# Per-batch store of the last pair's normalised rows, with named constants for the last item and the x load groups

A Trainium2 kernel in raw Bass, reviewed for correctness before it was run.

## The reference

~~~python
import numpy as np
import jax
import jax.numpy as jnp
def _softmax(x, axis=-1):
    return jax.nn.softmax(x, axis=axis)
def _gelu(x):
    return jax.nn.gelu(x, approximate=True)
def _silu(x):
    return jax.nn.silu(x)
def _sigmoid(x):
    return jax.nn.sigmoid(x)
def _layernorm(x, axis=-1, eps=1e-05):
    m = jnp.mean(x, axis=axis, keepdims=True)
    v = jnp.var(x, axis=axis, keepdims=True)
    return (x - m) / jnp.sqrt(v + eps)
def _scatter_add(tgt, idx, src, axis=0):
    return tgt.at[idx].add(src)
def _segment_sum(src, seg, n):
    return jax.ops.segment_sum(src, seg, n)
kernel_name = 'mk_xattn_ffn_d1_seqx_r4_4ec89c'
def setup_inputs(seed: int=0):
    np.random.seed(seed)
    _w = jnp.asarray
    def _rec_inputs():
        import jax
        import jax.numpy as jnp
        _rk = jax.random.key(seed)
        x = 7.22e-05 + 1 * jax.random.normal(jax.random.fold_in(_rk, 1), (16, 128, 256), jnp.float32)
        _lenS = 128 - jax.random.randint(jax.random.fold_in(_rk, 7), (16,), 0, max(1, 128 // 4) + 1, jnp.int32)
        _lenS2 = 128 - jax.random.randint(jax.random.fold_in(_rk, 8), (16,), 0, max(1, 128 // 4) + 1, jnp.int32)
        _ctx_1024P = jax.random.normal(jax.random.fold_in(_rk, 11), (16, 16, 256), jnp.float32)
        _ctx_1024c = jax.random.dirichlet(jax.random.fold_in(_rk, 511), 0.3 * jnp.ones((16,), jnp.float32), (16, 128))
        _ctx_1024t = jnp.einsum('bsk,bkd->bsd', _ctx_1024c, _ctx_1024P)
        _ctx_1024t = _ctx_1024t * jax.lax.rsqrt(jnp.mean(jnp.square(_ctx_1024t)) + 1e-12) * 0.953939
        ctx_1024 = 0.00191187 + 0.999416 * (_ctx_1024t + 0.3 * jax.random.normal(jax.random.fold_in(_rk, 611), (16, 128, 256), jnp.float32))
        return (x, ctx_1024)
    x, ctx_1024 = _rec_inputs()
    def _L0_xattn_setup():
        import jax, jax.numpy as jnp
        import numpy as np
        EPS = 1e-06
        def _rmsnorm(x, w, eps=EPS):
            x32 = x.astype(jnp.float32)
            var = jnp.mean(x32 * x32, axis=-1, keepdims=True)
            return (x32 * jax.lax.rsqrt(var + eps)).astype(x.dtype) * w
        key = jax.random.key(seed)
        ks = jax.random.split(key, 6)
        B, S, K, H = (4, 512, 64, 256)
        return {'hidden_states': jax.random.normal(ks[0], (B, S, H), jnp.float32), 'memory_state': jax.random.normal(ks[1], (B, K, H), jnp.float32), 'q_w': jax.random.normal(ks[2], (H, H), jnp.float32) * (1.0 / np.sqrt(H)), 'k_w': jax.random.normal(ks[3], (H, H), jnp.float32) * (1.0 / np.sqrt(H)), 'norm_w': jnp.ones((H,), jnp.float32), 'gate_w': jax.random.normal(ks[4], (H, H), jnp.float32) * 0.02, 'gate_b': jnp.zeros((H,), jnp.float32)}
    _L0_xattn_all = _L0_xattn_setup()
    _L0_xattn_in = {k: v for k, v in _L0_xattn_all.items() if k in ('q_w', 'k_w', 'norm_w', 'gate_w', 'gate_b')}
    del _L0_xattn_all
    def _L0_ffn_setup():
        import jax, jax.numpy as jnp
        import numpy as np
        S, B, D, E, C, FF = (512, 4, 256, 8, 512, 1024)
        N = S * B
        key = jax.random.key(seed)
        ks = jax.random.split(key, 7)
        return {'hidden_states': jax.random.normal(ks[0], (S, B, D), dtype=jnp.float32), 'combine_weights': jax.random.uniform(ks[1], (N, E), dtype=jnp.float32), 'top_idx': jax.random.randint(ks[2], (C, E), 0, N, dtype=jnp.int64), 'W1': jax.random.normal(ks[3], (E, D, FF), dtype=jnp.float32) * (1.0 / np.sqrt(D)), 'b1': jnp.zeros((E, FF), dtype=jnp.float32), 'W2': jax.random.normal(ks[4], (E, FF, D), dtype=jnp.float32) * (1.0 / np.sqrt(FF)), 'b2': jnp.zeros((E, D), dtype=jnp.float32)}
    _L0_ffn_all = _L0_ffn_setup()
    _L0_ffn_in = {k: v for k, v in _L0_ffn_all.items() if k in ('combine_weights', 'top_idx', 'W1', 'b1', 'W2', 'b2')}
    del _L0_ffn_all
    return {'x': x, 'ctx_1024': ctx_1024, 'L0_xattn_q_w': _L0_xattn_in['q_w'], 'L0_xattn_k_w': _L0_xattn_in['k_w'], 'L0_xattn_norm_w': _L0_xattn_in['norm_w'], 'L0_xattn_gate_w': _L0_xattn_in['gate_w'], 'L0_xattn_gate_b': _L0_xattn_in['gate_b'], 'L0_ffn_combine_weights': _L0_ffn_in['combine_weights'], 'L0_ffn_top_idx': _L0_ffn_in['top_idx'], 'L0_ffn_W1': _L0_ffn_in['W1'], 'L0_ffn_b1': _L0_ffn_in['b1'], 'L0_ffn_W2': _L0_ffn_in['W2'], 'L0_ffn_b2': _L0_ffn_in['b2']}
def reference(x, ctx_1024, L0_xattn_q_w, L0_xattn_k_w, L0_xattn_norm_w, L0_xattn_gate_w, L0_xattn_gate_b, L0_ffn_combine_weights, L0_ffn_top_idx, L0_ffn_W1, L0_ffn_b1, L0_ffn_W2, L0_ffn_b2):
    import jax
    import jax.numpy as jnp
    def _L0_xattn_ref(hidden_states, memory_state, q_w, k_w, norm_w, gate_w, gate_b):
        import jax, jax.numpy as jnp
        import numpy as np
        EPS = 1e-06
        def _rmsnorm(x, w, eps=EPS):
            x32 = x.astype(jnp.float32)
            var = jnp.mean(x32 * x32, axis=-1, keepdims=True)
            return (x32 * jax.lax.rsqrt(var + eps)).astype(x.dtype) * w
        B, S, H = hidden_states.shape
        K = memory_state.shape[1]
        scale = 1.0 / np.sqrt(H)
        normed = _rmsnorm(hidden_states, norm_w)
        v_pool = jnp.concatenate([normed, memory_state], axis=1)
        q = jnp.einsum('bsh,oh->bso', normed, q_w)
        k = jnp.einsum('bth,oh->bto', v_pool, k_w)
        logits = jnp.einsum('bsd,btd->bst', q, k) * scale
        local = jnp.tril(jnp.ones((S, S), bool))
        mask = jnp.concatenate([local, jnp.ones((S, K), bool)], axis=1)
        logits = jnp.where(mask[None], logits, -jnp.inf)
        attn = jax.nn.softmax(logits, axis=-1)
        h_tilde = jnp.einsum('bst,bth->bsh', attn, v_pool)
        alpha = jax.nn.sigmoid(jnp.einsum('bsh,oh->bso', hidden_states, gate_w) + gate_b)
        return (1.0 - alpha) * hidden_states + alpha * h_tilde
    def _L0_ffn_ref(hidden_states, combine_weights, top_idx, W1, b1, W2, b2):
        import jax, jax.numpy as jnp
        import numpy as np
        S, B, D, E, C, FF = (512, 4, 256, 8, 512, 1024)
        N = S * B
        s, b, d = hidden_states.shape
        x = hidden_states.reshape(-1, d)
        tok = top_idx.T
        gathered = x[tok]
        h = jax.nn.gelu(jnp.einsum('ecd,edf->ecf', gathered, W1) + b1[:, None, :])
        out_e = jnp.einsum('ecf,efd->ecd', h, W2) + b2[:, None, :]
        e_ids = jnp.arange(tok.shape[0])[:, None]
        w = combine_weights[tok, e_ids]
        weighted = (out_e * w[..., None]).reshape(-1, d)
        out = jnp.zeros_like(x).at[tok.reshape(-1)].add(weighted)
        return out.reshape(s, b, d)
    x = x + _L0_xattn_ref(_layernorm(x, axis=-1), ctx_1024, L0_xattn_q_w, L0_xattn_k_w, L0_xattn_norm_w, L0_xattn_gate_w, L0_xattn_gate_b)
    x = x + _L0_ffn_ref(_layernorm(x, axis=-1), L0_ffn_combine_weights, L0_ffn_top_idx, L0_ffn_W1, L0_ffn_b1, L0_ffn_W2, L0_ffn_b2)
    return x
_drawn_inputs = setup_inputs
def setup_inputs(seed=0):
    import zlib
    import numpy as np
    out = dict(_drawn_inputs(seed))
    spreads = {'L0_xattn_norm_w': (1.0, 0.6),
     'L0_xattn_gate_b': (0.0, 0.47),
     'L0_ffn_b1': (0.0, 0.1),
     'L0_ffn_b2': (0.0, 0.1)}
    factors = {}
    for name, (base, spread) in spreads.items():
        noise = np.random.default_rng([zlib.crc32(name.encode()), seed]).standard_normal(out[name].shape)
        drawn = base * np.exp(spread * noise) if base else spread * noise
        out[name] = jnp.asarray(drawn.astype(out[name].dtype))
    for name, factor in factors.items():
        out[name] = (out[name] * factor).astype(out[name].dtype)
    return out
~~~

## The kernel before

This version passed the check below.

Parts that the change does not touch are left out, as marked.

~~~python
import concourse.bass as bass
from concourse import mybir
from contextlib import ExitStack
def build_xattn_moe(nc, x_in, ctx_in, q_w, k_w, norm_w, gate_w, gate_b, comb_w, top_idx, W1, b1, W2, b2, out):
    F32, F32R, BF16, I32, U32 = (mybir.dt.float32, mybir.dt.float32r, mybir.dt.bfloat16,
                                 mybir.dt.int32, mybir.dt.uint32)
    ALU, ACT = mybir.AluOpType, mybir.ActivationFunctionType
    ds = bass.ds
    P = 128
    NB, S, H = x_in.shape
    N = NB * S
    KH = H // P
    NPAIR = NB // 2
    SCALE = float(H) ** -0.5
    C, NE = top_idx.shape
    FF = W1.shape[2]
    NF = FF // P
    NT = C // P
    ROW = H + NE
    LN_EPS, RMS_EPS = 1e-5, 1e-6
    PIECE = 512
    W1C = KH * FF
    WC = W1C + NF * H
    IDX_PARTS = 8
    NCH = 4
    CH = WC // NCH
    DUP = 1024.0
    SKIP = 4096.0
    MASKED = -1e30
    ctx = ExitStack()
    with ctx:
        def sb(name, shape, dt=F32):
            return ctx.enter_context(nc.sbuf_tensor(name, shape, dt))
        def sem(name):
            return ctx.enter_context(nc.semaphore(name))
        rows_dram = nc.dram_tensor("token_rows", [N, ROW], F32, kind="Internal").ap()
        ident = sb("ident", [P, P])
        causal = sb("causal", [P, 2 * S])
        norm_w_bc = sb("norm_w_bc", [P, 2 * H])
        norm_wT = sb("norm_wT", [P, KH])
        gate_b_bc = sb("gate_b_bc", [P, H])
        M_hi = sb("M_hi", [P, KH, H], F32R)
        M_lo = sb("M_lo", [P, KH, H], F32R)
        gateT_hi = sb("gateT_hi", [P, KH, H], F32R)
        gateT_lo = sb("gateT_lo", [P, KH, H], F32R)
        bias_rows = sb("bias_rows", [NE * NF, P])
        biasT = sb("biasT", [P, NE * NF])
        setup_or_probs = sb("setup_or_probs", [P, 3, KH * H])
        wts = setup_or_probs[:, :, :].rearrange("p n (k h) -> p n k h", k=KH)
        gate_t = setup_or_probs[:, 0, :]
        probs = setup_or_probs[:, 1, :].rearrange("p (b c) -> p b c", b=2)
        probsT = setup_or_probs[:, 2, :].rearrange("p (b j c) -> p b j c", b=2, j=2)
        x_all = sb("x_all", [P, NB * H])
        idx_all = sb("idx_all", [P, NT, NE], I32)
        idx_f = sb("idx_f", [P, NT * NE])
        idx_rows = sb("idx_rows", [P, C * NE], I32)
        x3 = x_all[:, :].rearrange("p (b h) -> p b h", h=H)
        bn6 = sb("bn6", [P, NB, 6])
        mv = sb("mv", [P, NB, 2])
        pow_in = sb("pow_in", [P, 2, NB])
        pow_out = sb("pow_out", [P, 2, NB])
        half_neg = sb("half_neg", [P, 2, NB])
        rms_t = sb("rms_t", [P, NB])
        rms = sb("rms", [P, NB])
        h = sb("h", [P, 2, 2, H])
        hn_cnat = sb("hn_cnat", [P, 2, 2 * 2 * H])
# ... lines 67 to 75 left out
        x2 = sb("x2", [P, 2, 2, H])
        xn2 = sb("xn2", [P, 2, 2, H])
        mx = sb("mx", [P, 2])
        neg_mx = sb("neg_mx", [P, 2])
# ... lines 80 to 106 left out
        banks = [ctx.enter_context(nc.psum_tensor(f"bank{i}", [P, 512], F32)) for i in range(8)]
# ... lines 108 to 171 left out
        shift_rdy = sem("x2_shift_ready")
        xn_rdy = sem("xn2_ready")
        x2_out = [sem(f"x2_stored{s}") for s in range(2)]
        xn_out = [sem(f"xn2_stored{s}") for s in range(2)]
        whi_rdy = sem("w_hi_ready")
        wlo0_rdy = sem("expert0_w_lo_ready")
# ... lines 178 to 192 left out
        accb_rdy = sem("bias_added_to_sums")
        new_rdy = sem("new_sums_ready")
        tot_rdy = sem("slot_totals")
        skip_rdy = sem("skip_ready")
        fac_rdy = sem("factor_ready")
        sidx_rdy = sem("scatter_idx_ready")
        waits_taken = sem("waits_taken")
        block = ctx.enter_context(nc.Block())
        def take_waits(eng):
            eng.sem_inc(waits_taken, 1)
        def each_item(eng, body):
            body(0, 0, 0)
            with eng.Fori(0, 3) as i:
                body(2 * i + 1, 1, i)
                body(2 * i + 2, 0, i + 1)
            body(7, 1, 3)
        def each_pair(eng, body):
            body(0, 0, 0)
            with eng.Fori(0, 2) as i:
                body(2 * i + 1, 1, i)
                body(2 * i + 2, 0, i + 1)
            body(5, 1, 2)
            body(6, 0, 3)
            body(7, 1, 3)
        def has_second_next(pair):
            return not isinstance(pair, int) or pair + 2 < NPAIR
        def steps_of(e):
            if is_first(e):
                return [(0, 0), (1, 0), (0, 1), (1, 1)] + [(f, None) for f in range(2, NF)]
            return [(f, None) for f in range(NF)]
        def steps_before(e):
            return 0 if is_first(e) else NF * e + 2
        def steps_until(e):
            return NF * e + NF + 2
        def side_work(e, j):
            if is_first(e):
                return {0: None, 1: 0, 2: None, 3: 1}.get(j, j - 2)
            return j
        def step_slots(half):
            return slice(0, C) if half is None else slice(half * C // 2, (half + 1) * C // 2)
        def step_tiles(half):
            return range(NT) if half is None else range(half * NT // 2, (half + 1) * NT // 2)
        def x_parts_before(e):
            return 0 if is_first(e) else KH * e + KH
        def is_first(item):
            return isinstance(item, int) and item == 0
        def is_last(item):
            return isinstance(item, int) and item == 7
        def w_chunk(e, c):
            if c < KH:
                return W1[ds(e, 1), c * P:(c + 1) * P, :].rearrange("e p f -> p (e f)")
            t = NF // (NCH - KH)
            return W2[ds(e, 1), (c - KH) * t * P:(c - KH + 1) * t * P, :].rearrange("e (f p) d -> p (e f) d", p=P)
        def w_chunk_dst(c):
            dst = w_raw[:, c * CH:(c + 1) * CH]
            return dst if c < KH else dst.rearrange("p (f d) -> p f d", d=H)
        @block.sync
        def _(sp):
            x_v = x_in.rearrange("b s h -> s b h")
            c_v = ctx_in.rearrange("b s h -> s b h")
            def row_broadcast(dst, vec):
                n = vec.shape[0]
                return sp.dma_start(dst, vec.rearrange("(a h) -> a h", a=1).broadcast_to([P, n]))
            def load_x(g, b0, b1_):
                sp.dma_start(x3[:, b0:b1_, :], x_v[:, b0:b1_, :]).then_inc(x_in_s[g], 16)
            def load_ctx(p):
                sp.dma_start(cnat[:, p % 2, :, :], c_v[:, 2 * p:2 * p + 2, :]).then_inc(c_in_s[p % 2], 16)
            def load_weight(n, w, loaded):
                sp.dma_start(wts[:, n, :, :], w.rearrange("(k p) h -> p k h", p=P)).then_inc(loaded, 16)
            load_x(0, 0, 2)
            sp.dma_start(norm_wT[:, :], norm_w.rearrange("(k p) -> p k", p=P), allow_slow_non_contiguous=True)\
                .then_inc(nwT_in, 16)
            load_weight(0, q_w, wts_in)
# ... lines 266 to 273 left out
            load_ctx(1)
            load_x(3, 10, NB)
            for c in range(NCH):
                sp.dma_start(w_chunk_dst(c), w_chunk(0, c)).then_inc(w_in[c], 16)
            sp.dma_start(bias_rows[:, :], b1.rearrange("e (f p) -> (e f) p", p=P)).then_inc(bias_in, 16)
            sp.dma_start(idx_all[:, :, :], top_idx.rearrange("(p t) e -> p t e", t=NT)).then_inc(idx_in, 16)
            sp.dma_start(rows_dram[:, H:ROW], comb_w).then_inc(comb_in, 16)
            out_v = out.rearrange("b s h -> s b h")
            rows_v = rows_dram.rearrange("(b s) r -> s b r", s=S)
            def load_lists(part):
                n = C * NE // IDX_PARTS
                row_broadcast(idx_rows[:, part * n:(part + 1) * n],
                              top_idx.rearrange("c e -> (c e)")[part * n:(part + 1) * n]).then_inc(idxrows_in, 16)
            load_lists(0)
            load_lists(1)
            sp.wait_ge(pv_mm, 1)
            load_ctx(2)
            for r in range(NPAIR):
                sp.wait_ge(x2_rdy, r + 1)
                sp.dma_start(out_v[:, 2 * r:2 * r + 2, :], x2[:, r % 2, :, :]).then_inc(x2_out[r % 2], 16)
                if r + 3 < NPAIR:
                    sp.wait_ge(pv_mm, r + 2)
                    load_ctx(r + 3)
                sp.wait_ge(xn_rdy, 2 * r + 2)
                sp.dma_start(rows_v[:, 2 * r:2 * r + 2, 0:H], xn2[:, r % 2, :, :]).then_inc(xn_out[r % 2], 16)
                if r + 2 < IDX_PARTS:
                    load_lists(r + 2)
                if r == NPAIR - 1:
                    for t in range(NT):
                        sp.wait_ge(first_rows_in[t], 16)
                if r % 2 == 1:
                    sp.wait_ge(wlo0_rdy, r + 1)
                    sp.dma_start(w_chunk_dst(r // 2), w_chunk(1, r // 2)).then_inc(w_in[r // 2], 16)
            sp.wait_ge(pv_mm, NPAIR)
            row_broadcast(b2_bc, b2.rearrange("e h -> (e h)")).then_inc(b2_in, 16)
            with sp.Fori(2, NE) as e:
                for c in range(NCH):
                    sp.wait_ge(wlo_rdy, 8 * e - 16 + 2 * c + 2)
                    sp.dma_start(w_chunk_dst(c), w_chunk(e, c)).then_inc(w_in[c], 16)
        @block.gpsimd
        def _(pool):
# ... lines 315 to 318 left out
            g.memset(causal[:, :], 0.0).then_inc(consts, 1)
            pool.wait_ge(consts, 3)
            g.affine_select(out=ident[:, :], in_=ident[:, :], compare_op=ALU.not_equal, fill=1.0, base=0,
                            pattern=[[-1, P]], channel_multiplier=1).then_inc(ident_rdy, 1)
            g.affine_select(out=causal[:, 0:S], in_=causal[:, 0:S], compare_op=ALU.is_ge, fill=MASKED, base=0,
                            pattern=[[-1, S]], channel_multiplier=1).then_inc(ident_rdy, 1)
            def x_powers(b0, b1_, n):
                pool.wait_ge(st_x, n)
                g.tensor_tensor(pow_out[:, :, b0:b1_], pow_in[:, :, b0:b1_], half_neg[:, :, b0:b1_], ALU.pow)\
                    .then_inc(pow_rdy, 1)
            def normed_rows(p, s):
                pool.wait_ge(hn_rdy, 2 * p + 2)
                g.tensor_tensor(normed[:, s, :, :].rearrange("p b h -> p (b h)"),
                                hn[:, s, :, :].rearrange("p b h -> p (b h)"), norm_w_bc[:, :], ALU.mult)\
                    .then_inc(n_rdy, 1)
            x_powers(0, 2, 1)
            x_powers(2, 4, 2)
            pool.wait_ge(bc_in, 48)
            normed_rows(0, 0)
            def rstd(r, s):
                pool.wait_ge(ve_rdy, r + 1)
                g.tensor_tensor(rstd2[:, s, :], var_eps[:, s, :], half_neg[:, 0, 0:2], ALU.pow).then_inc(rstd_rdy, 1)
            def expert0_lo(p):
                pool.wait_ge(whi_rdy, p + 1)
                col = ds(p * PIECE, PIECE)
                g.tensor_tensor(w_lo[:, 0, col], w_raw[:, col], w_hi[:, 0, col].bitcast(F32), ALU.subtract)\
                    .then_inc(wlo0_rdy, 1)
            def attention(p, s, use):
                pool.wait_ge(h_rdy, 2 * p + 2)
                g.tensor_tensor(x_plus_h[:, s, :], x_all[:, ds(p * (2 * H), 2 * H)],
                                h[:, s, :, :].rearrange("p b h -> p (b h)"), ALU.add).then_inc(xh_rdy, 1)
# ... lines 350 to 352 left out
                if not is_last(p):
                    if not is_first(p):
                        pool.wait_ge(pv_mm, p)
                        take_waits(pool)
                    normed_rows(p + 1, 1 - s)
                if is_first(p):
                    x_powers(10, NB, 4)
                else:
                    rstd(p - 1, 1 - s)
                if not is_last(p):
                    expert0_lo(p)
            each_pair(pool, attention)
            def seen_tile(t):
                g.affine_select(out=seen[:, t, :], in_=seen[:, t, :], compare_op=ALU.is_ge, fill=DUP, base=-t,
                                pattern=[[1, C]], channel_multiplier=-NT).then_inc(seen_rdy, 1)
            pool.wait_ge(pv_mm, NPAIR)
            g.memset(seen, 1.0).then_inc(consts, 1)
            pool.wait_ge(consts, 4)
            for t in range(NT - 1):
                seen_tile(t)
            rstd(7, 1)
            seen_tile(NT - 1)
            expert0_lo(7)
            idx = bass.IndirectOffsetOnAxis
            flat = out.rearrange("b s h -> (b s) h")
            def gather_rows(s):
                take_waits(pool)
                for t in range(NT):
                    g.indirect_dma_start(xg[:, s, t, :], None, rows_dram, idx(gidx[:, s, t:t + 1].bitcast(U32), 0))\
                        .then_inc(xg_in[s], 16)
            def gather_sums(s):
                take_waits(pool)
                for t in range(NT):
                    g.indirect_dma_start(accg[:, t, :], None, flat, idx(gidx[:, s, t:t + 1].bitcast(U32), 0))\
                        .then_inc(acc_in, 16)
            def scatter_sums(e):
                for t in range(NT):
                    pool.wait_ge(new_rdy, NT * e + t + 1)
                    take_waits(pool)
                    g.indirect_dma_start(flat, idx(sidx[:, t:t + 1].bitcast(U32), 0), newrow[:, t, :], None,
                                         bounds_check=N - 1, oob_is_err=False).then_inc(scat, 16)
            pool.wait_ge(comb_in, 16)
            for s in range(2):
                pool.wait_ge(xn_out[s], 16 * (NPAIR // 2) + 16)
                pool.wait_ge(x2_out[s], 16 * (NPAIR // 2) + 16)
            pool.wait_ge(gidx_rdy, 1)
            for t in range(NT):
                g.indirect_dma_start(xg[:, 0, t, :], None, rows_dram, idx(gidx[:, 0, t:t + 1].bitcast(U32), 0))\
                    .then_inc(first_rows_in[t], 16)
            def expert(e, s, use):
                if not is_last(e):
                    pool.wait_ge(gidx_rdy, e + 2)
                    gather_rows(1 - s)
                if not is_first(e):
                    scatter_sums(e - 1)
                    pool.wait_ge(scat, 16 * NT * e)
                gather_sums(s)
            each_item(pool, expert)
            scatter_sums(7)
            pool.wait_ge(scat, 16 * NT * NE)
        @block.scalar
        def _(act):
            a = nc.scalar
            for s in range(2):
                act.sem_inc(x2_out[s], 16)
                act.sem_inc(xn_out[s], 16)
            def normed_transposed(p, s):
                for k in range(KH):
                    a.activation(keysT[:, s, :, k, 0:S], ps_hnT[:, k, :, :], ACT.Copy, scale=norm_wT[:, k:k + 1])\
                        .then_inc(nT_ev, 1)
            def hn_transposed(p, s):
                act.wait_ge(hnT_mm, p + 1)
                a.copy(hnT_hi[:, s, :, :], ps_hnT.rearrange("p k b t -> p k (b t)")).then_inc(hnT_ev, 1)
            def query(p):
# ... lines 427 to 446 left out
            normed_transposed(1, 1)
            def normalised_x2(r, s, use):
                act.wait_ge(xn_out[s], 16 * use + 16)
                act.wait_ge(shift_rdy, r + 1)
                for b in range(2):
                    a.activation(xn2[:, s, b, :], x2[:, s, b, :], ACT.Identity, bias=shift2[:, s, b:b + 1],
                                 scale=rstd2[:, s, b:b + 1]).then_inc(xn_rdy, 1)
            def expert0_hi(p):
                col = ds(p * PIECE, PIECE)
                a.copy(w_hi[:, 0, col], w_raw[:, col]).then_inc(whi_rdy, 1)
            def attention(p, s, use):
# ... lines 458 to 465 left out
                if has_second_next(p):
                    normed_transposed(p + 2, s)
                act.wait_ge(gate_rdy, 2 * p + 2)
                a.activation(gate_t, gate_t, ACT.Tanh, scale=0.5).then_inc(tanh_rdy, 1)
                if not is_last(p):
                    query(p + 1)
                    context_transposed(p + 1, 1 - s)
                if is_first(p):
                    for c in range(NCH):
                        act.wait_ge(w_in[c], 16)
                if not is_last(p):
                    expert0_hi(p)
                if not is_first(p):
                    normalised_x2(p - 1, 1 - s, use if s == 1 else use - 1)
            each_pair(act, attention)
            normalised_x2(7, 1, 3)
            expert0_hi(NPAIR - 1)
            act.wait_ge(setup_mm, 4)
            a.copy(biasT[:, :], banks[0][:, 0:NE * NF]).then_inc(setup_ev, 1)
            def x_hi_part(e, s):
                for k in range(KH):
                    act.wait_ge(xT_mm, x_parts_before(e) + k + 1)
                    a.copy(x_hi[:, s, k, :], ps_xT[k][:, :]).then_inc(xhi_rdy, 1)
            def first_x_hi(half):
                for k in range(KH):
                    act.wait_ge(xT_mm, KH * half + k + 1)
                    a.copy(x_hi[:, 0, k, step_slots(half)], ps_xT0[half][k]).then_inc(xhi_rdy, 1)
            a.activation(rinv[:, :], junk[:, 0:2], ACT.Gelu_apprx_tanh)
            first_x_hi(0)
            def expert(e, s, use):
                for j, (f, half) in enumerate(steps_of(e)):
                    c = step_slots(half)
                    act.wait_ge(up_mm, steps_before(e) + j + 1)
                    bias = biasT[:, ds(e * NF + f, 1)]
                    if is_last(e) and j == NF - 1:
                        for part in range(2):
                            c = step_slots(part)
                            a.activation(g32[:, j % 2, c], ps_up[j % 2][:, c], ACT.Gelu_apprx_tanh, bias=bias)
                            a.activation(g_hi[:, j % 2, c], ps_up[j % 2][:, c], ACT.Gelu_apprx_tanh, bias=bias)\
                                .then_inc(last_g_half if part == 0 else g_rdy, 1)
                        continue
                    a.activation(g32[:, j % 2, c], ps_up[j % 2][:, c], ACT.Gelu_apprx_tanh, bias=bias)
                    a.activation(g_hi[:, j % 2, c], ps_up[j % 2][:, c], ACT.Gelu_apprx_tanh, bias=bias)\
                        .then_inc(g_rdy, 1)
                    if is_first(e) and j == 1:
                        first_x_hi(1)
                    part = side_work(e, j)
                    if part is not None and not is_last(e):
                        if part % 2 == 0:
                            act.wait_ge(w_in[part // 2], 16 * e + 32)
# ... lines 516 to 521 left out
        def _(dve):
# ... lines 523 to 623 left out
            def attention(p, s, use):
                last_use = use if s == 1 else use - 1
                if not is_first(p):
                    if has_second_next(p):
# ... lines 628 to 634 left out
                    take_waits(dve)
                    v.tensor_tensor_reduce(out=probs[:, b, :], in0=ps_log[b], in1=causal[:, :], scale=1.0,
                                           scalar=-3.0e38, op0=ALU.add, op1=ALU.max, accum_out=mx[:, b:b + 1])\
                        .then_inc(log_rdy, 1)
                for b in range(2):
                    dve.wait_ge(log_rdy, 2 * p + b + 1)
                    v.tensor_scalar(neg_mx[:, b:b + 1], mx[:, b:b + 1], -SCALE, None, ALU.mult).then_inc(neg_rdy, 1)
                if not is_first(p):
                    mix(p - 1)
                    residual(p - 1, 1 - s, last_use)
                else:
                    hnT_low(1, 1)
                    dve.wait_ge(n_rdy, 1)
                    dve.wait_ge(pow_rdy, 3)
                    hn_rows(2, 0)
                if isinstance(p, int) and 2 * p == 10:
                    x_rms(10, NB, 5)
                dve.wait_ge(gate_mm, p + 1)
                if isinstance(p, int):
                    dve.wait_ge(x_steps, steps[0])
                if not is_first(p):
                    dve.wait_ge(mix_rdy, p)
                for b in range(2):
                    v.scalar_tensor_tensor(gate_t[:, b * H:(b + 1) * H], ps_gate[:, b, :], rms[:, ds(2 * p + b, 1)],
                                           gate_b_bc[:, :], ALU.mult, ALU.add).then_inc(gate_rdy, 1)
                if is_first(p):
                    x_stats(10, NB, 3)
                else:
                    stats2(p - 1, 1 - s)
                if has_second_next(p):
                    hnT_low(p + 2, s)
                if is_first(p):
                    x_variances(10, NB)
                else:
                    aggr2(p - 1, 1 - s)
                    if not is_last(p):
# ... lines 671 to 682 left out
            v.tensor_copy(gidx[:, 0, :], idx_all[:, :, 0]).then_inc(gidx_rdy, 1)
            last_s = (NPAIR - 1) % 2
            def last_pair_diff(b):
                v.scalar_tensor_tensor(diff[:, b, :], ps_pv[:, b, :], rinv[:, b:b + 1], h[:, last_s, b, :],
                                       ALU.mult, ALU.subtract).then_inc(last_steps, 1)
            dve.wait_ge(mix_rdy, NPAIR - 1)
            dve.wait_ge(ri_rdy, NPAIR)
            dve.wait_ge(pv_mm, NPAIR)
            last_pair_diff(0)
            last_pair_diff(1)
            shift(NPAIR - 2, 1 - last_s)
            dve.wait_ge(tanh_rdy, NPAIR)
            for b in range(2):
                dve.wait_ge(last_steps, b + 1)
                v.scalar_tensor_tensor(diff[:, b, :], gate_t[:, b * H:(b + 1) * H], 1.0, diff[:, b, :],
                                       ALU.add, ALU.mult).then_inc(last_steps, 1)
            dve.wait_ge(xh_rdy, NPAIR)
            dve.wait_ge(x2_out[last_s], 16 * (NPAIR // 2))
            for b in range(2):
                dve.wait_ge(last_steps, b + 3)
                x2_half = v.scalar_tensor_tensor(x2[:, last_s, b, :], diff[:, b, :], 0.5,
                                                 x_plus_h[:, last_s, b * H:(b + 1) * H], ALU.mult, ALU.add)
                x2_half.then_inc(last_steps if b == 0 else x2_rdy, 1)
            for b in range(2):
                if b == 0:
                    dve.wait_ge(last_steps, 5)
                else:
                    dve.wait_ge(x2_rdy, NPAIR)
                v.bn_stats(bn6b[:, b, :], x2[:, last_s, b, :]).then_inc(st2, 1)
            aggr2(NPAIR - 1, last_s)
            shift(NPAIR - 1, last_s)
            def first_x_lo(half):
                for k in range(KH):
# ... lines 716 to 725 left out
            def add_bias(e, tiles):
                dve.wait_ge(acc_in, 16 * NT * (e + 1))
                dve.wait_ge(fac_rdy, e + 1)
                for t in tiles:
                    v.scalar_tensor_tensor(accg[:, t, :], b2_bc[:, ds(e * H, H)], factor[:, t:t + 1], accg[:, t, :],
                                           ALU.mult, ALU.add).then_inc(accb_rdy, 1)
            def new_sums(e, tiles):
                dve.wait_ge(accb_rdy, NT * e + NT)
                for t in tiles:
# ... lines 735 to 737 left out
            TOTALS_AT = (1, 2, 3, 4)
# ... lines 739 to 743 left out
            def expert(e, s, use):
# ... lines 745 to 749 left out
                for j, (f, half) in enumerate(steps_of(e)):
                    c = step_slots(half)
                    if j == 0 and not is_first(e):
                        new_sums(e - 1, range(NT // 2))
                    if is_last(e) and j == NF - 1:
                        for part in range(2):
                            c = step_slots(part)
                            if part == 0:
                                dve.wait_ge(last_g_half, 1)
                            else:
                                dve.wait_ge(g_rdy, steps_until(e))
                            v.tensor_tensor(g_lo[:, j % 2, c], g32[:, j % 2, c], g_hi[:, j % 2, c].bitcast(F32),
                                            ALU.subtract).then_inc(last_glo_half if part == 0 else glo_rdy, 1)
                        continue
                    dve.wait_ge(g_rdy, steps_before(e) + j + 1)
                    v.tensor_tensor(g_lo[:, j % 2, c], g32[:, j % 2, c], g_hi[:, j % 2, c].bitcast(F32), ALU.subtract)\
                        .then_inc(glo_rdy, 1)
                    if j == 0 and not is_first(e):
                        new_sums(e - 1, range(NT // 2, NT))
                    if is_first(e) and j == 1:
                        first_x_lo(1)
                    part = side_work(e, j)
# ... lines 772 to 780 left out
                    if part in TOTALS_AT:
                        n = TOTALS_AT.index(part)
                        if is_first(e) and n == 0:
                            dve.wait_ge(idxrows_in, 16 * IDX_PARTS)
                            dve.wait_ge(idx_rdy, 1)
# ... lines 786 to 790 left out
                        slot_total(e, n)
                    if part == (NF - 3 if is_last(e) else NF - 2):
                        dve.wait_ge(tot_rdy, NT * e + NT)
                        v.tensor_tensor(factor[:, :], total[:, :],
                                        xg[:, s, :, ds(e + H, 1)].rearrange("p t a -> p (t a)"), ALU.mult)\
                            .then_inc(fac_rdy, 1)
                        v.tensor_scalar(skip_f[:, :], total[:, :], DUP, SKIP, ALU.is_ge, ALU.mult).then_inc(skip_rdy, 1)
                        dve.wait_ge(skip_rdy, e + 1)
                        if not is_first(e):
                            dve.wait_ge(scat, 16 * NT * e)
                        v.tensor_tensor(sidx[:, :], skip_f[:, :],
                                        idx_f[:, :].rearrange("p (t e) -> p t e", e=NE)[:, :, ds(e, 1)]
                                        .rearrange("p t a -> p (t a)"), ALU.add).then_inc(sidx_rdy, 1)
                        if is_first(e):
                            dve.wait_ge(b2_in, 16)
                        add_bias(e, range(NT) if is_last(e) else range(NT // 2))
                    if part == NF - 1 and not is_last(e):
                        add_bias(e, range(NT // 2, NT))
            each_item(dve, expert)
            dve.wait_ge(sidx_rdy, NE)
            new_sums(7, range(NT))
        @block.tensor
        def _(pe):
            t_ = nc.tensor
            def keep_warm(n):
                for _ in range(n):
                    t_.matmul(banks[5][:, :], junk[:, 0:P], junk[:, :], start=True, stop=True)
            pe.wait_ge(warm_rdy, 1)
            keep_warm(9)
            pe.wait_ge(wts_in, 32)
            pe.wait_ge(ident_rdy, 2)
            def M_rows(m):
                for k in range(KH):
                    last = t_.matmul(ps_log[m], wts[:, 0, k, m * P:(m + 1) * P], wts[:, 1, k, :],
                                     start=(k == 0), stop=(k == KH - 1))
                last.then_inc(setup_mm, 1)
# ... lines 827 to 834 left out
            def three_passes(dst, lhs_hi, lhs_lo, rhs_hi, rhs_lo, first, last_one):
                t_.matmul(dst, lhs_hi, rhs_hi, start=first, stop=False)
                t_.matmul(dst, lhs_hi, rhs_lo, start=False, stop=False)
                return t_.matmul(dst, lhs_lo, rhs_hi, start=False, stop=last_one)
            def context_transposes(p, s, use):
                pe.wait_ge(c_in_s[s], 16 * use + 16)
# ... lines 841 to 864 left out
            def attention(p, s, use):
# ... lines 866 to 874 left out
                if is_first(p):
                    pe.wait_ge(setup_lo, 3)
                else:
                    pe.wait_ge(gate_rdy, 2 * p)
                for b in range(2):
# ... lines 880 to 899 left out
                for b in range(2):
                    for j in range(2):
                        values = normed if j == 0 else cnat
                        last = t_.matmul(ps_pv[:, b, :], probsT[:, b, j, :], values[:, s, b, :],
                                         start=(j == 0), stop=(j == 1))
                last.then_inc(pv_mm, 1)
            each_pair(pe, attention)
            pe.wait_ge(bias_in, 16)
            t_.transpose(banks[0][:, 0:NE * NF], bias_rows[:, :], ident[0:NE * NF, 0:NE * NF]).then_inc(setup_mm, 1)
            def rows_transposed(e, s, rounds):
                pe.wait_ge(xg_in[s], 16 * NT * rounds)
# ... lines 911 to 915 left out
            def w_lo_wait(e, pieces):
                if is_first(e):
                    pe.wait_ge(wlo0_rdy, pieces)
                else:
                    pe.wait_ge(wlo_rdy, 8 * e - 8 + pieces)
            def up(e, s, j):
                f, half = steps_of(e)[j]
                cols = step_slots(half)
                if not (is_first(e) and j < 2):
                    pe.wait_ge(g_rdy, steps_before(e) + j - 1)
                dst = ps_up[j % 2][:, cols]
                if f == 0:
# ... lines 928 to 937 left out
                    last.then_inc(up_mm, 1)
                    return
                for k in range(KH):
                    c = slice(k * FF + f * P, k * FF + (f + 1) * P)
                    last = three_passes(dst, w_hi[:, s, c], w_lo[:, s, c], x_hi[:, s, k, cols], x_lo[:, s, k, cols],
                                        k == 0, k == KH - 1)
                last.then_inc(up_mm, 1)
            def down(e, s, j):
                f, half = steps_of(e)[j]
                if f == 0:
                    w_lo_wait(e, 8)
                by_halves = is_last(e) and j == -1
                if by_halves:
                    pe.wait_ge(last_glo_half, 1)
                else:
                    pe.wait_ge(glo_rdy, steps_before(e) + j + 1 if j >= 0 else steps_until(e))
                for t in step_tiles(half):
                    if by_halves and t == NT // 2:
                        pe.wait_ge(glo_rdy, steps_until(e))
                    if f == 0 and not is_first(e):
                        pe.wait_ge(new_rdy, NT * e - NT + t + 1)
                    g = slice(t * P, (t + 1) * P)
                    c = slice(W1C + f * H, W1C + (f + 1) * H)
                    last = three_passes(ps_down[t], g_hi[:, j % 2, g], g_lo[:, j % 2, g], w_hi[:, s, c],
                                        w_lo[:, s, c], f == 0, f == NF - 1)
                    if f == NF - 1:
                        last.then_inc(out_mm, 1)
            for s in range(2):
                pe.wait_ge(xn_out[s], 16 * (NPAIR // 2) + 16)
            keep_warm(8)
            for t in range(NT):
                pe.wait_ge(first_rows_in[t], 16)
                half, col = t // (NT // 2), t % (NT // 2) * P
                for k in range(KH):
                    last = t_.transpose(ps_xT0[half][k][:, col:col + P], xg[:, 0, t, k * P:(k + 1) * P], ident[:, :])
                    if t % (NT // 2) == NT // 2 - 1:
                        last.then_inc(xT_mm, 1)
                if t % 2 == 0:
                    keep_warm(2 - t // 2)
                if t == NT // 2 - 1:
                    up(0, 0, 0)
                    up(0, 0, 1)
            def expert(e, s, use):
                if not is_first(e):
                    up(e, s, 0)
                    down(e - 1, 1 - s, -1)
                    up(e, s, 1)
                down(e, s, 0)
                for j in range(2, len(steps_of(e))):
                    if side_work(e, j) == 4 and not is_last(e):
                        rows_transposed(e + 1, 1 - s, use + 1)
                    up(e, s, j)
                    down(e, s, j - 1)
            each_item(pe, expert)
            down(7, 1, -1)
_INS = ['x', 'ctx_1024', 'L0_xattn_q_w', 'L0_xattn_k_w', 'L0_xattn_norm_w', 'L0_xattn_gate_w', 'L0_xattn_gate_b',
        'L0_ffn_combine_weights', 'L0_ffn_top_idx', 'L0_ffn_W1', 'L0_ffn_b1', 'L0_ffn_W2', 'L0_ffn_b2']
def kernel(**inputs):
    import numpy as _np
    import concourse.bacc as _bacc
    from concourse import mybir as _mybir
    from concourse.bass_utils import run_bass_kernel_spmd as _run
    nc = _bacc.Bacc("TRN2", target_bir_lowering=False, num_devices=1)
    arrays, args = {}, []
    for name in _INS:
        a = _np.ascontiguousarray(inputs[name])
        arrays[f"in_{name}_dram"] = a
        args.append(nc.dram_tensor(f"in_{name}_dram", a.shape, _mybir.dt.from_np(a.dtype), kind="ExternalInput").ap())
    args.append(nc.dram_tensor("out_0_dram", inputs["x"].shape, _mybir.dt.float32, kind="ExternalOutput").ap())
    build_xattn_moe(nc, *args)
    r = _run(nc, [arrays], core_ids=[0])
    return r.results[0]["out_0_dram"]
~~~

## The change

The last pair's normalised rows are the last data the first expert gather waits for, so their store is split in two. Batch 14's rows leave as soon as its activation finishes, while batch 15's are still being computed. The totals that GpSimd and TensorE wait for on `xn_out` rise to count the extra store. The literal 7 for the last item and the 10 in `2 * p == 10` are also replaced by `LAST` and `X_GROUPS`, with an assert that the pair and expert counts agree with `LAST`.

~~~diff
--- before.py
+++ after.py
@@ -20,14 +20,17 @@
     LN_EPS, RMS_EPS = 1e-5, 1e-6
     PIECE = 512
     W1C = KH * FF
     WC = W1C + NF * H
+    X_GROUPS = ((0, 2), (2, 4), (4, 10), (10, NB))
     IDX_PARTS = 8
     NCH = 4
     CH = WC // NCH
     DUP = 1024.0
     SKIP = 4096.0
     MASKED = -1e30
+    LAST = 7
+    assert NPAIR == LAST + 1 and NE == LAST + 1
     ctx = ExitStack()
     with ctx:
         def sb(name, shape, dt=F32):
             return ctx.enter_context(nc.sbuf_tensor(name, shape, dt))
@@ -204,17 +207,17 @@
             body(0, 0, 0)
             with eng.Fori(0, 3) as i:
                 body(2 * i + 1, 1, i)
                 body(2 * i + 2, 0, i + 1)
-            body(7, 1, 3)
+            body(LAST, 1, 3)
         def each_pair(eng, body):
             body(0, 0, 0)
             with eng.Fori(0, 2) as i:
                 body(2 * i + 1, 1, i)
                 body(2 * i + 2, 0, i + 1)
-            body(5, 1, 2)
-            body(6, 0, 3)
-            body(7, 1, 3)
+            body(LAST - 2, 1, 2)
+            body(LAST - 1, 0, 3)
+            body(LAST, 1, 3)
         def has_second_next(pair):
             return not isinstance(pair, int) or pair + 2 < NPAIR
         def steps_of(e):
             if is_first(e):
@@ -236,9 +239,9 @@
             return 0 if is_first(e) else KH * e + KH
         def is_first(item):
             return isinstance(item, int) and item == 0
         def is_last(item):
-            return isinstance(item, int) and item == 7
+            return isinstance(item, int) and item == LAST
         def w_chunk(e, c):
             if c < KH:
                 return W1[ds(e, 1), c * P:(c + 1) * P, :].rearrange("e p f -> p (e f)")
             t = NF // (NCH - KH)
@@ -293,10 +296,15 @@
                 sp.dma_start(out_v[:, 2 * r:2 * r + 2, :], x2[:, r % 2, :, :]).then_inc(x2_out[r % 2], 16)
                 if r + 3 < NPAIR:
                     sp.wait_ge(pv_mm, r + 2)
                     load_ctx(r + 3)
-                sp.wait_ge(xn_rdy, 2 * r + 2)
-                sp.dma_start(rows_v[:, 2 * r:2 * r + 2, 0:H], xn2[:, r % 2, :, :]).then_inc(xn_out[r % 2], 16)
+                if r == LAST:
+                    for b in range(2):
+                        sp.wait_ge(xn_rdy, 2 * r + b + 1)
+                        sp.dma_start(rows_v[:, 2 * r + b, 0:H], xn2[:, r % 2, b, :]).then_inc(xn_out[r % 2], 16)
+                else:
+                    sp.wait_ge(xn_rdy, 2 * r + 2)
+                    sp.dma_start(rows_v[:, 2 * r:2 * r + 2, 0:H], xn2[:, r % 2, :, :]).then_inc(xn_out[r % 2], 16)
                 if r + 2 < IDX_PARTS:
                     load_lists(r + 2)
                 if r == NPAIR - 1:
                     for t in range(NT):
@@ -369,11 +377,11 @@
             g.memset(seen, 1.0).then_inc(consts, 1)
             pool.wait_ge(consts, 4)
             for t in range(NT - 1):
                 seen_tile(t)
-            rstd(7, 1)
+            rstd(LAST, 1)
             seen_tile(NT - 1)
-            expert0_lo(7)
+            expert0_lo(LAST)
             idx = bass.IndirectOffsetOnAxis
             flat = out.rearrange("b s h -> (b s) h")
             def gather_rows(s):
                 take_waits(pool)
@@ -392,9 +400,9 @@
                     g.indirect_dma_start(flat, idx(sidx[:, t:t + 1].bitcast(U32), 0), newrow[:, t, :], None,
                                          bounds_check=N - 1, oob_is_err=False).then_inc(scat, 16)
             pool.wait_ge(comb_in, 16)
             for s in range(2):
-                pool.wait_ge(xn_out[s], 16 * (NPAIR // 2) + 16)
+                pool.wait_ge(xn_out[s], 16 * (NPAIR // 2) + 16 + 16 * s)
                 pool.wait_ge(x2_out[s], 16 * (NPAIR // 2) + 16)
             pool.wait_ge(gidx_rdy, 1)
             for t in range(NT):
                 g.indirect_dma_start(xg[:, 0, t, :], None, rows_dram, idx(gidx[:, 0, t:t + 1].bitcast(U32), 0))\
@@ -407,9 +415,9 @@
                     scatter_sums(e - 1)
                     pool.wait_ge(scat, 16 * NT * e)
                 gather_sums(s)
             each_item(pool, expert)
-            scatter_sums(7)
+            scatter_sums(LAST)
             pool.wait_ge(scat, 16 * NT * NE)
         @block.scalar
         def _(act):
             a = nc.scalar
@@ -477,9 +485,9 @@
                     expert0_hi(p)
                 if not is_first(p):
                     normalised_x2(p - 1, 1 - s, use if s == 1 else use - 1)
             each_pair(act, attention)
-            normalised_x2(7, 1, 3)
+            normalised_x2(LAST, 1, 3)
             expert0_hi(NPAIR - 1)
             act.wait_ge(setup_mm, 4)
             a.copy(biasT[:, :], banks[0][:, 0:NE * NF]).then_inc(setup_ev, 1)
             def x_hi_part(e, s):
@@ -646,9 +654,9 @@
                     hnT_low(1, 1)
                     dve.wait_ge(n_rdy, 1)
                     dve.wait_ge(pow_rdy, 3)
                     hn_rows(2, 0)
-                if isinstance(p, int) and 2 * p == 10:
+                if isinstance(p, int) and p == X_GROUPS[-1][0] // 2:
                     x_rms(10, NB, 5)
                 dve.wait_ge(gate_mm, p + 1)
                 if isinstance(p, int):
                     dve.wait_ge(x_steps, steps[0])
@@ -807,9 +815,9 @@
                     if part == NF - 1 and not is_last(e):
                         add_bias(e, range(NT // 2, NT))
             each_item(dve, expert)
             dve.wait_ge(sidx_rdy, NE)
-            new_sums(7, range(NT))
+            new_sums(LAST, range(NT))
         @block.tensor
         def _(pe):
             t_ = nc.tensor
             def keep_warm(n):
@@ -962,9 +970,9 @@
                                         w_lo[:, s, c], f == 0, f == NF - 1)
                     if f == NF - 1:
                         last.then_inc(out_mm, 1)
             for s in range(2):
-                pe.wait_ge(xn_out[s], 16 * (NPAIR // 2) + 16)
+                pe.wait_ge(xn_out[s], 16 * (NPAIR // 2) + 16 + 16 * s)
             keep_warm(8)
             for t in range(NT):
                 pe.wait_ge(first_rows_in[t], 16)
                 half, col = t // (NT // 2), t % (NT // 2) * P
@@ -988,9 +996,9 @@
                         rows_transposed(e + 1, 1 - s, use + 1)
                     up(e, s, j)
                     down(e, s, j - 1)
             each_item(pe, expert)
-            down(7, 1, -1)
+            down(LAST, 1, -1)
 _INS = ['x', 'ctx_1024', 'L0_xattn_q_w', 'L0_xattn_k_w', 'L0_xattn_norm_w', 'L0_xattn_gate_w', 'L0_xattn_gate_b',
         'L0_ffn_combine_weights', 'L0_ffn_top_idx', 'L0_ffn_W1', 'L0_ffn_b1', 'L0_ffn_W2', 'L0_ffn_b2']
 def kernel(**inputs):
     import numpy as _np
~~~

## The check

The check is the build for the chip, then a run in the instruction-level simulator with its race detector on. The run must end, and the outputs must be finite and agree with the reference within bounds. The ways it can end:

A. it passes
B. a data race: two accesses to the same memory (SBUF, PSUM or DRAM) that nothing orders, a PSUM bank conflict among them
C. a semaphore race: a wait that different increments can meet, or an increment or clear that is not ordered with a wait and can change what the wait sees
D. deadlock or hang: instructions wait on each other for ever, whether the build finds the cycle, the simulator stops, or the run times out
E. NaN or inf turns up in an output or on the way
F. wrong values: finite, but they differ from the reference by more than the check allows
G. a read of memory that was never written or still holds another tile's data, or an access out of bounds
H. the build refuses the kernel: no space, an operand or instruction that the hardware rules do not allow, or a check of the builder such as low-precision accumulation
I. the chip stops the program with an error

## The review, before the run

**Counts on `xn_out` (highest risk).** ScalarE starts each semaphore with `act.sem_inc(xn_out[s], 16)`.
- Slot 0 receives the stores of pairs 0, 2, 4 and 6: 16 + 4·16 = 80. The wait for s = 0 is `16 * (NPAIR // 2) + 16 + 16 * s` = 80.
- Slot 1 receives pairs 1, 3 and 5 once each and pair 7 twice: 16 + 3·16 + 2·16 = 96. The wait for s = 1 is 64 + 16 + 16 = 96.
- GpSimd and TensorE both carry the new expression. Each waits for the whole total, so neither can pass while one of the two last stores is still in flight.

**Intermediate waits on the same semaphore.** `normalised_x2` waits for `16 * use + 16`.
- For pair 7 (s = 1, use = 3) that is 64, made up of the initial 16 and pairs 1, 3 and 5.
- The two new stores must not help to meet it. They are issued only after `xn_rdy` reaches 15 and 16, and those counts come from pair 7's activations, which ScalarE runs after it has passed the wait for 64. Their increments therefore cannot arrive early.
- No shown wait stops at 80 on slot 1, the one value that either of the two concurrent stores could supply.
- Several DMAs in flight on one semaphore with a wait only for the full total is already the pattern of `idxrows_in`, waited at `16 * IDX_PARTS`.

**`xn_rdy`.** Each activation in `normalised_x2` adds 1, in ScalarE order. Pairs 0–6 give 14, batch 0 of pair 7 gives 15 and batch 1 gives 16. The waits `2 * r + b + 1` are 15 and 16, so each store follows the write it reads.

**`xn2` overlap.** While the first DMA reads `xn2[:, 1, 0, :]`, ScalarE may be writing `xn2[:, 1, 1, :]`. These are separate 1 KiB ranges in each partition. No later `normalised_x2` call writes slot 1.

**`rows_dram`.** `rows_v[:, 14, 0:H]` and `rows_v[:, 15, 0:H]` are disjoint blocks of 128 rows. The combine weights go to columns `H:ROW`, guarded by `comb_in`. The first gather follows 80, 96 and `comb_in`, so it sees every row. Later gathers on GpSimd come after those waits.

**Shapes.** `rows_v` is [128, 16, ROW]. An integer in the middle axis leaves [128, 256], which matches `xn2[:, r % 2, b, :]`. Integer indices in the middle of rearranged views are used elsewhere (`probs[:, b, :]`). Both sides are fp32 with contiguous rows.

**Deadlock.** SP's trip r = 7 waits for `xn_rdy` at 15 and 16, issues both stores, and only then waits for `first_rows_in`. The gathers behind that semaphore need 96, which is reachable by then. ScalarE's pair-7 activations need nothing later from SP.

**`x2_out`.** Its stores are not split: 16 + 4·16 = 80 per slot, and the wait stays at 80. This is correct.

**Constants.**
- NB = 16 gives NPAIR = 8, and NE = 8, so the assert holds.
- `LAST - 2`, `LAST - 1` and `LAST` are 5, 6 and 7, as before.
- `X_GROUPS[-1][0] // 2` is 5, the same trip as `2 * p == 10`.
- The loop in SP is a Python `range`, so `r == LAST` is decided at build time.
- No shown function assigns either name locally.

**PSUM and numerics.** No matmul, bank or arithmetic changes. TensorE's altered wait only precedes `keep_warm(8)` and the transposes, and the transposes are also guarded by `first_rows_in`.

**Least trusted place.** The total on `xn_out[1]` deserves the least trust, because a hidden waiter at 80 in the omitted lines would be ambiguous. `xn2` is written by ScalarE and read by SP, and ScalarE, GpSimd and TensorE are the waiters shown, so another is unlikely.

Chances: A 94%, B 1.5%, C 2%, D 0.8%, E 0.2%, F 0.5%, G 0.3%, H 0.6%, I 0.1%.

Forecast: A

## The result

The version passed the check.

## Which parts matter

Each of these was run through the same check:

- the change without its part at lines 240 to 375 (from `return isinstance(item, int) and item == 7`) of the kernel before: deadlocked ("DeadlockException: Deadlock detected! / simulate(): machine quiescent with 56 timeline(s) still parked — deadlock: /   core 0 I-133: parked on SemWait { wait: SyncWait { sync_type: semaphore, id: 172, ant_name: Some("first_rows_gathered0"), wait_mode: sem_ge_imm, wait_value: Some(16), wait_reg: None }, receive_overhead_ns: 0 }")
- the change without its part at lines 396 to 411 (from `pool.wait_ge(xn_out[s], 16 * (NPAIR // 2) + 16)`) of the kernel before: failed with a semaphore race ("SemaphoreRace: Pool (I-324) waits for semaphore $165 xn2_stored1 >= 80, which can be met by SP (I-129) (incremented it to 80) and also by SP (I-131) (incremented it to 96): on hardware the wait may pass after either.")
- the change without its part at lines 811 to 992 (from `new_sums(7, range(NT))`) of the kernel before: failed with a semaphore race ("SemaphoreRace: PE (I-2519) waits for semaphore $165 xn2_stored1 >= 80, which can be met by SP (I-129) (incremented it to 80) and also by SP (I-131) (incremented it to 96): on hardware the wait may pass after either.")

## Why

The change puts one more DMA completion on `xn_out[1]`. It passes because every wait for the final count there moved with it, and no increment can come early enough to meet an earlier wait.

**The total on slot 1.** ScalarE seeds each semaphore with `act.sem_inc(xn_out[s], 16)`. Pairs 1, 3 and 5 add 16 each, which gives 64. Pair 7 now adds 16 twice, for 80 and then 96. The new expression `16 * (NPAIR // 2) + 16 + 16 * s` gives 64 + 16 + 16 = 96 for `s = 1`. For `s = 0` it gives 80, which is right for the unsplit pairs 0, 2, 4 and 6.

Three runs with a part left out bear this arithmetic out.
- With GpSimd's wait left at the old total, the tool names `xn2_stored1 >= 80`, met by an SP increment "to 80" and by another "to 96". Those are the two stores of the last pair.
- With TensorE's wait left at the old total, the same message comes back for PE. Read from the code, that wait stands before `keep_warm(8)`, and the transposes of each tile `t` that follow stand behind `pe.wait_ge(first_rows_in[t], 16)`. Stale rows are therefore not the likely outcome there, but the check refuses the ambiguous wait all the same.
- With the store left whole and the waits raised, the run deadlocks, parked on `first_rows_gathered0` at 16.

**The deadlock, in code order.** On SP, trip r = 7 issues the pair's one store and then reaches `sp.wait_ge(first_rows_in[t], 16)`. On GpSimd, the wait for `xn_out[1]` at 96 stands before the gathers that increment `first_rows_in`. Without the split, slot 1 ends at 80 and nothing after SP's wait adds to it. GpSimd never reaches the gathers, so SP waits for ever. The message does not name the engine of the parked instruction. SP is the reading of the code, since TensorE would already be stopped at its own wait for 96.

**Earlier waits on slot 1.** `normalised_x2` waits for `16 * use + 16`, which is 64 for pair 7. SP issues the two new stores only after `xn_rdy` reaches 15 and 16. ScalarE makes those increments after it has passed the wait for 64, so neither store can help to meet it.

**Source of each store.** Pairs 0 to 6 bring `xn_rdy` to 14, and pair 7's two activations bring it to 15 and 16. `sp.wait_ge(xn_rdy, 2 * r + b + 1)` asks for 15 before batch 0 and 16 before batch 1. A wait of 15 for both would let the second DMA read `xn2[:, 1, 1, :]` while it is being written (not run). The first DMA and the second activation touch different halves of the slot, and the two destinations are `rows_v[:, 14, 0:H]` and `rows_v[:, 15, 0:H]`.

**Names.** `LAST` is 7, and `X_GROUPS[-1][0] // 2` is 5, the same trip as `2 * p == 10`. The assert holds with NPAIR = NE = 8. The renamings were not run apart from the parts that contain them.

The evidence does not show that the split saves any time, nor what values the run would give with either wait left at 80, since the check stops at the race.

## On a chip

The Trainium skill's "DMA: Bandwidth & Descriptors" says that DMAs sharing a semaphore can fill an intermediate count with each other's engine completions, so only the full total shows that both have landed. By the code's count 96 is that total, so the same argument should carry to the chip. No run on a chip is shown, and nothing shown measures whether the earlier half-store helps.

## The review in hindsight

The review was right, and the deciding step was the per-slot sum: "16 + 3·16 + 2·16 = 96", set against both changed waits, with the note that neither can pass "while one of the two last stores is still in flight". The two runs with a wait left at its old total print 80 and the same 96.

It also looked for a waiter left at the old total and named 80 as "the one value that either of the two concurrent stores could supply". That is the fault both race messages report once a wait is put back. Its worry about a hidden waiter in the omitted lines is answered by the pass, since the race detector reported none.

Its deadlock paragraph found that the gathers "need 96, which is reachable by then". The run without the split shows the other side, where 96 is not reachable and the machine stops. No real flaw stands out.

## What to carry to other kernels

When one DMA is split into two on the same semaphore, recount that semaphore from its seed and raise every wait for a count that includes or follows the split store, the final value among them, on every engine. With both stores free to be in flight at once, a wait left at the old total is a semaphore race, and here it failed the check even where another wait appears to guard the data. A wait raised without the extra increment is a deadlock when, as here, nothing that can still run adds to the semaphore. Then confirm that the new increments cannot help to meet the earlier waits on the same semaphore; here they cannot be issued before those waits have passed.
